# A change to a kernel

A Trainium2 kernel in raw Bass. Each change is traced through the code before it is run; then its result is given, and at the end why.

## The inputs

The reference program's inputs, by name, type and shape:

~~~text
L0_attn_x: float32 [8, 512, 128]
L0_attn_Wg: float32 [128, 128]
L0_attn_bg: float32 [128]
L0_attn_Wi: float32 [128, 128]
L0_attn_bi: float32 [128]
L0_attn_A: float32 [128]
L0_attn_Bp: float32 [128]
L0_attn_Cp: float32 [128]
L0_attn_Dp: float32 [128]
L0_attn_gamma: float32 [128]
L0_attn_beta: float32 [128]
L0_attn_Wfg: float32 [128, 128]
L0_attn_bfg: float32 [128]
L0_attn_Wfu: float32 [128, 128]
L0_attn_bfu: float32 [128]
L0_attn_Wfd: float32 [128, 128]
L0_attn_bfd: float32 [128]
L0_attn_Wo: float32 [128, 128]
L0_attn_bo: float32 [128]
L0_ffn_Wg: float32 [128, 12]
L0_ffn_Wup: float32 [12, 128, 512]
L0_ffn_bup: float32 [12, 512]
L0_ffn_Wdown: float32 [12, 512, 128]
L0_ffn_bdown: float32 [12, 128]
~~~

## The kernel

This version passes the check below. Parts that the changes do not touch are left out, as marked.

~~~python
from contextlib import ExitStack
import concourse.bass as bass
from concourse import mybir
F32 = mybir.dt.float32
BF16 = mybir.dt.bfloat16
F16 = mybir.dt.float16
U32 = mybir.dt.uint32
I32 = mybir.dt.int32
ALU = mybir.AluOpType
ACT = mybir.ActivationFunctionType
AX = mybir.AxisListType
P = 128
D = 128
HID = 512
C = HID // P
E = 12
EX = E + 1
K = 3
T = 4096
NH = 2
NT = T // P // NH
NQ = NT // 4
NTL = (K * NT * P + E * (P - 1)) // P
NG = (NTL + 3) // 4
GA = -((E * (P - 1) - K * NT * P * 3 // 4) // P) // 4
# ... lines 26 to 32 stand in the diff
NYS = 6
NROW = 7
RSQRT_SEED = float(0x5F3759DF)
R2, R1, R0 = 0.375145406, -3.335914569, 5.001549558
COUNTS = "worked out on the chip from counts of at most a half's tokens"
NPH = 4
TILES = [(n, n % 2, k) for n in range(NPH) for k in range(NTL)]
NI = len(TILES)
def size(g):
    return min(4, NTL - 4 * g)
# ... lines 43 to 74 left out
]
TABLES_A = [("V", "A0", 0), ("V", "A1", 1), ("V", "A2", 2)]
# ... lines 77 to 85 stand in the diff
        for x in engines:
            slots[x][i].append((kind, h, q, p))
    def tables(a, b, h, p):
        for engines, kind, at in TABLES_A:
            put(engines, a + at, kind, h, 0, p)
        for engines, kind, at in TABLES_B:
# ... lines 92 to 94 left out
    for engines, kind, q in FIRST:
        put(engines, -1, kind, 0, q, 0)
    for engines, kind, at in BIAS:
        put(engines, at, kind, 0, 0, 0)
    for q in range(NQ):
        for engines, kind, at in ROUTE:
            put(engines, ROUTE_AT[q] + at, kind, 1, q, 0)
    tables(*TABLES_AT[0], 1, 0)
    for n in (1, 2):
        h = n - 1
        for q in range(NQ):
            put("G", NTL * n + max(0, CHAIN[-1][2][NQ - 1] - NTL), "Y", h, q, 0)
        for q in range(NQ):
            for engines, kind, at in CHAIN:
                put(engines, NTL * n + at[q], kind, h, q, 1)
        tables(*(NTL * n + at for at in TABLES_AT[n]), h, 1)
# ... lines 111 to 116 stand in the diff
READ = {("A2", 1): 2, ("A3", 0): 3, ("A5", 1): 2}
def downs(i):
    return [i - 2, i - 1, i] if i == NI - 1 else [i - 2] if i >= 2 else []
def next_group(i):
    n, _, k = TILES[i]
    if k == (2 if n else 3):
# ... lines 123 to 128 stand in the diff
def firsts(i):
    n, _, k = TILES[i]
# ... lines 131 to 135 left out
def ring():
    used, last = {}, {}
    free, now, n = [0] * 4, -1, 0
    def take(step, count):
        nonlocal n
        for u in range(count):
            b = min(range(4), key=lambda x: (free[x], (x - n) % 4))
            used.setdefault(step, []).append((4 + b, last.get(b)))
            last[b] = (step, u)
            free[b] = now + READ.get((step[0], u), 1)
            n = b + 1
    take(("B", 0, 0, 0), 1)
    for i in range(-1, NI):
        now = i
        if i >= 0:
            for n0, j in firsts(i)[0] + firsts(i)[1]:
                take(("X", NG * n0, j, 0), 1)
# ... lines 153 to 159 stand in the diff
    def __init__(self, sem):
        self.sem, self.n = sem, 0
    def on(self, i):
        i.then_inc(self.sem, 1)
        self.n += 1
        return self.n
def macaron_kernel(nc, a, out):
    with ExitStack() as ctx:
        def sb(name, shape, dt=F32):
            return ctx.enter_context(nc.sbuf_tensor(name, shape, dt))
        def sem(name):
            return ctx.enter_context(nc.semaphore(name))
        psum = [ctx.enter_context(nc.psum_tensor(f"ps{i}", [P, 512], F32)) for i in range(8)]
# ... lines 173 to 176 left out
        yk = nc.dram_tensor("yk", [K * NT * P, D], F32, kind="Internal").ap()
        WU = [sb(f"WU{i}", [P, HID]) for i in range(NW)]
        WD = sb("WD", [P, E, HID])
        BU = sb("BU", [P, E * C])
        BD = sb("BD", [P, E * D])
        X = sb("X", [P, NH * NT, D])
        XN = [sb(f"XN{h}", [P, NT, DX[h]]) for h in range(NH)]
# ... lines 184 to 188 left out
        ident = sb("ident", [P, P])
        LT = sb("LT", [P, P], BF16)
        ones = sb("ones", [P, P], BF16)
        ioei, ioe = sb("ioei", [P, EX], I32), sb("ioe", [P, EX])
        capi, cap = sb("capi", [P, EX], I32), sb("cap", [P, EX])
# ... lines 194 to 199 stand in the diff
        st16, mv16 = sb("st16", [P, NT, 6]), sb("mv16", [P, NT, 2])
        v16, nr16, na16, nb16 = (sb(n, [P, NT]) for n in ("v16", "nr16", "na16", "nb16"))
# ... lines 202 to 205 left out
        PI, PM = sb("PI", [P, NT, K], I32), sb("PM", [P, NT, K], I32)
        PF, TF = sb("PF", [P, NT, K]), sb("TF", [P, NT, K])
        SG = sb("SG", [P, NTL], U32)
        ge0, EFf, ei0 = sb("ge0", [1, 4, E]), sb("EFf", [1, 4]), sb("ei0", [1, 4])
        eF = sb("eF", [1, 4], U32)
        EFp, eip = sb("EFp", [1, NTL]), sb("eip", [1, NTL])
        gl = sb("gl", [P, 1])
        one = sb("one", [P, EX])
        pad = sb("pad", [P, DX[1]])
        bur = sb("bur", [E * C, P])
        bor = [sb(f"bor{i}", [1, D]) for i in range(3)]
        bob = [sb(f"bob{i}", [1, D], BF16) for i in range(3)]
        BO3 = sb("BO3", [3, D], BF16)
        wfdT, wfo = sb("wfdT", [P, D]), sb("wfo", [P, D])
        sT, tg, ag = ([sb(f"{n}{c}", [P, 512]) for c in range(NQ)] for n in ("sT", "tg", "ag"))
# ... lines 221 to 232 left out
        V = [sb(f"V{h}", [P, NT, 8]) for h in range(NH)]
        dV, eV = sb("dV", [P, NT, K]), sb("eV", [P, NT, K])
        sV, rV = sb("sV", [P, NT]), sb("rV", [P, NT])
        WK = [sb(f"WK{h}", [P, NT, K]) for h in range(NH)]
        SX = [sb(f"SX{h}", [P, K, NT], U32) for h in range(NH)]
        RC = [sb(f"RC{h}", [P, 2, E]) for h in range(NH)]
        cnt, nte, end, base, dlt = (sb(n, [P, EX]) for n in ("cnt", "nte", "end", "base", "dlt"))
# ... lines 240 to 244 left out
        EF = [sb(f"EF{n}", [P, NTL]) for n in range(NPH)]
# ... lines 246 to 265 stand in the diff
        s_xn, s_tp, s_te, s_lg, s_m, s_ct, s_sx, s_taba, s_tab, s_dV, s_eV, s_sy, s_ep = (sem(n) for n in (
            "s_xn", "s_tp", "s_te", "s_lg", "s_m", "s_ct", "s_sx", "s_taba", "s_tab", "s_dV", "s_eV", "s_sy", "s_ep"))
        s_l0, s_xd, s_xn0, s_m0, s_ct0, s_sl0, s_end, s_tab0, s_tf, s_oh, s_ot, s_to, s_inv, s_sg = (sem(n) for n in (
            "s_l0", "s_xd", "s_xn0", "s_m0", "s_ct0", "s_sl0", "s_end", "s_tab0", "s_tf", "s_oh", "s_ot", "s_to", "s_inv",
            "s_sg"))
        s_x0, s_x1 = ([sem(f"{n}{j}") for j in range(4)] for n in ("s_x0", "s_x1"))
        s_xp0, s_xh0 = sem("s_xp0"), sem("s_xh0")
        s_xg = [sem(f"s_xg{i}") for i in range(NXL)]
        s_sc = [[sem(f"s_sc{h}{x}") for x in "ab"] for h in range(NH)]
        s_pad = [sem(f"s_pad{h}") for h in range(NH)]
        s_w = [sem(f"s_w{i}") for i in range(NW)]
        s_xl = [sem(f"s_xl{i}") for i in range(NXL)]
        s_xp, s_xh, s_row, s_up, s_h, s_dn, s_Y = (sem(n) for n in (
            "s_xp", "s_xh", "s_row", "s_up", "s_h", "s_dn", "s_Y"))
        s_ys, s_yk = ([sem(f"{n}{i}") for i in range(NYS)] for n in ("s_ys", "s_yk"))
        s_yg = [sem(f"s_yg{t}") for t in range(NT)]
        s_cb = [sem(f"s_cb{q}") for q in range(NQ)]
        s_l1, s_l2, s_n1, s_t1, s_e1, s_g2, s_i2, s_a2, s_c1, s_du, s_c2, s_t3, s_l3, s_n3 = (sem(n) for n in (
# ... lines 284 to 291 stand in the diff
        WDf = WD[:, :, :].rearrange("p e n -> p (e n)")
        def drained(use):
            (kind, h, q, p), u = use
            r, c = 4 * (2 * p + h) + q + 1, 4 * h + q + 1
            return {"T": (s_te, r), "L": (s_m, r), "K": (s_sx, r - NQ), "KB": (s_sl0, 1), "I": (s_sg, 1), "A1": (s_e1, c), "A2": ((s_a2, c), (s_c1, 2 * c - 1))[u % 2],
                    "A3": (s_n3, c), "A4": (s_e4, c), "A5": ((s_a5, s_u5)[u % 2], c), "A7": (s_X, c), "W0": (s_wt, 1), "W1": (s_wb, 2),
                    "X": (s_xh, h - h // NG) if h % NG else (s_xh0, 4 * (h // NG) + q + 1), "B": (s_bu, 1)}[kind]
# ... lines 299 to 306 left out
        def stored(m):
            if m < 3 * NG:
                return s_ys[m % NYS], 16 * (m // NYS + 1)
            return s_yk[m % NYS], 16 * sum(size(x % NG) for x in range(3 * NG, m + 1) if x % NYS == m % NYS)
# ... lines 311 to 316 left out
        def _(e):
            w_at, pad_at = {}, {}
            def load_x(q):
                e.dma_start(X[:, 4 * q:4 * q + 4, :], xv[:, 4 * q:4 * q + 4, :]).then_inc(s_x[q], 16)
            load_x(0)
            e.dma_start(wgate[:], a["ffn_Wg"]).then_inc(s_wg, 16)
# ... lines 323 to 329 stand in the diff
            e.dma_start(BD[:], a["ffn_bdown"].rearrange("(o e) d -> o (e d)", o=1).to_broadcast([P, E * D])
                        ).then_inc(s_bd, 16)
            e.wait_ge(s_cst, 1)
            e.dma_start(xn0[0:1, :], pad[0:1, 0:D]).then_inc(s_xn0, 16)
            for q in range(NQ):
                e.wait_ge(*((s_xd, q + 1) if q < NQ - 1 else (s_xn, 1)))
                e.dma_start(xn0[1:1 + NT * P, :].rearrange("(t p) d -> p t d", p=P)[:, 4 * q:4 * q + 4, :],
                            XN[0][:, 4 * q:4 * q + 4, 0:D]).then_inc(s_xn0, 16)
            for q in range(NQ, NH * NQ):
                load_x(q)
            for n in vec:
                e.dma_start(vec[n][:], a["attn_" + n].rearrange("(p o) -> p o", o=1)).then_inc(s_v, 16)
            for n in wat:
                e.dma_start(wat[n][:], a["attn_" + n]).then_inc(s_v, 16)
            e.wait_ge(s_cst, 1)
            for h in range(NH):
                e.dma_start(xs[h][E * CAP:ROWS, :], pad[:, 0:DX[h]]).then_inc(s_pad[h], 16)
# ... lines 347 to 359 left out
            def load_rows(m):
                n, g = m // NG, m % NG
                h = n % 2
                e.wait_ge(*tables_of(n, g))
                at = table(e, eR[n], g, ROWS - P)
                if g == 0:
                    e.wait_ge(*scattered(h, 0, n))
                if g == GA:
                    e.wait_ge(*scattered(h, NQ - 1, n))
                    e.wait_ge(s_pad[h], 16 * (1 + E * ((n + 1) // 2)))
                if m >= NXL:
                    e.wait_ge(s_xp, m - NXL + 1)
                if m >= 3 * NG + NXL:
                    e.wait_ge(s_row, g - NXL + 1)
                for j in range(size(g)):
                    e.dma_start(xl[m % NXL][:, j, 0:DX[h]], xs[h][bass.ds(at[j], P), :]
                                ).then_inc(s_xl[m % NXL] if g else s_x1[j], 16)
            def pads(h, x, p):
                n = 2 * p + h
                if x % 2 == 0:
                    e.wait_ge(s_ep, n)
                    _, at = nc.values_load_multi_w_load_instructions(
# ... lines 382 to 385 left out
                if p and h:
                    e.wait_ge(s_xp, NG * (h + 1))
                for j in (0, 1):
                    e.dma_start(xs[h][bass.ds(pad_at[2 * (x % 2) + j], P), :], pad[:, 0:DX[h]]).then_inc(s_pad[h], 16)
            def bias3():
# ... lines 391 to 396 stand in the diff
                    for t in range(NT):
                        e.wait_ge(s_yg[t], 16 * K)
                e.wait_ge(s_Y, NTL * n + 4 * g + size(g))
                e.dma_start(ys[n % 2].rearrange("(j p) d -> p j d", p=P)[:, 4 * g:4 * g + size(g), :],
                            Ys[m % NYS][:, 0:size(g), :]).then_inc(s_ys[m % NYS], 16)
            def store(g, a=0, b=4):
                e.dma_start(ov[:, 4 * g + a:4 * g + b, :], X[:, 4 * g + a:4 * g + b, :]).then_inc(s_out, 16)
            for i in range(4):
                load_w(i)
            for i, (n, h, k) in enumerate(TILES):
# ... lines 407 to 411 left out
                for q in range(2):
                    if n == 3 and k == FINAL_AT[4 * q + 3] + 4:
# ... lines 414 to 433 stand in the diff
            store(4)
            e.wait_ge(s_fin, 4)
            store(5)
            e.wait_ge(s_fe, 2)
            store(6)
            e.wait_ge(s_fin, 5)
            store(7)
            e.wait_ge(s_fin, 6)
            store(3, 0, 3)
            e.wait_ge(s_fin, 7)
            store(3, 3, 4)
            e.wait_ge(s_out, 16 * (NH * NQ + 1))
        @block.gpsimd
        def _(e):
# ... lines 448 to 450 left out
            e.affine_select(out=ident[:], in_=ident[:], compare_op=ALU.not_equal, fill=1.0, base=0, pattern=[[-1, P]],
                            channel_multiplier=1).then_inc(s_id, 1)
# ... lines 453 to 459 left out
            e.iota(toki[:], [[P, NT]], base=0, channel_multiplier=1).then_inc(s_iota, 1)
            po.on(e.memset(LT[:], 1.0))
            e.wait_ge(s_pool, po.n)
            po.on(e.affine_select(out=LT[:], in_=LT[:], compare_op=ALU.is_gt, fill=0.0, base=0, pattern=[[1, P]],
# ... lines 464 to 469 stand in the diff
                ge0[:], iotl[0:1, 0:4].rearrange("p (i o) -> p i o", o=1).to_broadcast([1, 4, E]),
                end[0:1, 0:E].rearrange("p (o e) -> p o e", o=1).to_broadcast([1, 4, E]), ALU.subtract))
# ... lines 472 to 538 left out
            for i in range(NTL, NI):
                for kind, h, q, p in SLOTS["G"][i]:
# ... lines 541 to 543 left out
                    elif kind == "Y":
                        for t in range(4 * q, 4 * q + 4):
# ... lines 546 to 552 stand in the diff
                scatter_y(3 * NTL + x)
            while got < K * NT:
# ... lines 555 to 557 left out
        def _(e):
            wd_at = {}
            def bank(step, u=0):
                b, before = USED[step][u]
                if before:
                    e.wait_ge(*drained(before))
                return psum[b]
            def turn4(ps, src):
                for j in range(4):
                    i = e.transpose(ps[:, j * P:(j + 1) * P], src[j], ident[:])
# ... lines 568 to 573 stand in the diff
                    e.wait_ge(*((s_xd, r) if r < NQ else (s_xn, r - 3)))
                    turn4(bank(step), xrq).then_inc(s_tp, 1)
                elif kind == "L":
                    e.wait_ge(s_te, r)
                    lg = bank(step)
# ... lines 579 to 581 left out
                elif kind == "KB":
# ... lines 583 to 588 left out
                    e.matmul(ct[:, NT * E:(NT + 1) * E], ones[:], MC16[:, :, NT - 1], start=True, stop=True,
                             skip_group_check=True).then_inc(s_ct0, 1)
# ... lines 591 to 599 left out
                elif kind == "K":
# ... lines 601 to 606 left out
                    e.matmul(ct[:, 4 * E:5 * E], ones[:], MC[q][:, :, 3], start=True, stop=True,
                             skip_group_check=True).then_inc(s_ct, 1)
# ... lines 609 to 621 left out
                elif kind == "A5":
                    e.wait_ge(s_e4, c)
                    e.matmul(bank(step)[:], wat["Wfg"][:], sT[q][:], start=True, stop=True).then_inc(s_g5, 1)
                    e.matmul(bank(step, 1)[:], wat["Wfu"][:], sT[q][:], start=True, stop=True).then_inc(s_i5, 1)
                elif kind == "W0":
                    e.transpose(bank(step)[:, 0:D], wat["Wfd"][:], ident[:]).then_inc(s_wp, 1)
                elif kind == "W1":
# ... lines 629 to 631 left out
                    e.matmul(wo[0:1, D:2 * D], vec["bfd"][:, 0:1], wat["Wo"][:], start=True, stop=True,
                             skip_group_check=True).then_inc(s_wo, 1)
                elif kind == "A7":
                    e.wait_ge(s_u5, c)
                    e.wait_ge(s_wb, 2)
                    e.wait_ge(s_b3, 48)
                    po = bank(step)
                    e.matmul(po[:, :].rearrange("p (t d) -> p t d", d=D), ones[0:3, :],
                             BO3[:, :].rearrange("p (o d) -> p o d", o=1).to_broadcast([3, 4, D]), start=True, stop=True)
                    for j in range(4):
# ... lines 642 to 647 stand in the diff
                e.wait_ge(*landed(m))
                for j in range(size(g)):
                    i = e.transpose(ps[:, j * P:(j + 1) * P], xl[m % NXL][:, j, 0:D], ident[:])
# ... lines 651 to 654 left out
            def turn_first(n, j):
# ... lines 656 to 658 left out
                e.transpose(ps[:, 0:P], xl[m % NXL][:, j, 0:D], ident[:]).then_inc(s_xp0 if j < 3 else s_xp, 1)
# ... lines 660 to 666 left out
            def up(i):
                n, h, k = TILES[i]
                m, j = NG * n + k // 4, k % 4
                e.wait_ge(s_w[i % NW], 16 * (i // NW + 1))
                e.wait_ge(*((s_xh, m - n) if k >= 4 else (s_xh0, 4 * n + j + 1)))
                if i >= 2:
# ... lines 673 to 679 stand in the diff
                r = wd_at.pop((NG * n + k // 4, k % 4))
                e.wait_ge(s_h, i + 1)
                if i >= 2:
                    e.wait_ge(s_Y, i - 1)
                for c in range(C):
                    x = e.matmul(YB[i % 2][:, 0:D], hT[i % 3][:, c * P:(c + 1) * P], WDf[:, bass.ds(r + c * P, P)],
# ... lines 686 to 692 stand in the diff
            warm(26)
            for step in SLOTS["P"][-1]:
# ... lines 695 to 698 left out
            e.wait_ge(s_wdn, 16 * E)
            e.wait_ge(s_v, 16 * (len(vec) + len(wat)))
            for i in range(NI):
# ... lines 702 to 708 left out
                if next_group(i) is not None and next_group(i) % NG:
                    turn_x(next_group(i))
                for step in SLOTS["P"][i]:
# ... lines 712 to 730 stand in the diff
                if kind == "T":
                    e.wait_ge(s_tp, r)
                    e.activation(sT[q][:], ps[0][:], ACT.Copy).then_inc(s_te, 1)
# ... lines 734 to 754 left out
                elif kind == "A1":
                    e.wait_ge(s_t1, c)
                    e.activation(sT[q][:], ps[0][:], ACT.Copy).then_inc(s_e1, 1)
                elif kind in ("A2", "A5"):
# ... lines 759 to 764 stand in the diff
                elif kind == "C2":
                    e.wait_ge(s_c1, 2 * c)
                    e.activation(ag[q][:], tg[q][:], ACT.Copy, scale=cD[:, 0:1]).then_inc(s_du, 1)
# ... lines 768 to 777 left out
                elif kind == "W0":
                    e.wait_ge(s_wp, 1)
                    e.activation(wfdT[:], ps[0][:, 0:D], ACT.Copy).then_inc(s_wt, 1)
                elif kind == "W1":
                    e.wait_ge(s_wo, 1)
                    e.wait_ge(s_wb, 1)
                    e.activation(wfo[:], ps[0][:, 0:D], ACT.Copy, scale=0.5).then_inc(s_wb, 1)
# ... lines 785 to 789 left out
                elif kind == "Z":
                    n = 2 * p + h
                    e.wait_ge(s_dV, n + 1)
                    e.activation(eV[:], dV[:], ACT.Exp).then_inc(s_eV, 1)
                    e.activation(gl[:], gl[:], ACT.Gelu)
            def turn_x(m):
                n, g = m // NG, m % NG
                w = size(g) * P
                e.wait_ge(*tables_of(n, g))
# ... lines 799 to 808 stand in the diff
                    e.wait_ge(*tables_of(n, 0))
# ... lines 810 to 819 stand in the diff
                b = b_at.pop((NG * n + k // 4, k % 4))
                e.wait_ge(s_up, i + 1)
                if i >= 3:
                    e.wait_ge(s_dn, i - 2)
# ... lines 824 to 828 left out
            e.activation(BU[:], psum[USED[("B", 0, 0, 0)][0][0]][:, 0:E * C], ACT.Copy).then_inc(s_bu, 1)
# ... lines 830 to 832 left out
            for i in range(NI):
# ... lines 834 to 841 left out
                if k == 2 and n:
                    m = NG * n - 1
                    e.wait_ge(s_Y, NTL * n)
                    e.dma_start(ys[(n - 1) % 2].rearrange("(j p) d -> p j d", p=P)[:, 4 * (NG - 1):NTL, :],
                                Ys[m % NYS][:, 0:size(NG - 1), :]).then_inc(s_ys[m % NYS], 16)
                if next_group(i) is not None and next_group(i) % NG:
                    turn_x(next_group(i))
# ... lines 849 to 864 stand in the diff
            dv = Tick(s_dv)
            bd_at = {}
            def stat(q, j, src):
                dv.on(e.bn_stats(st6[q][:, j, :], src))
# ... lines 869 to 904 left out
            def combine2(h, t):
# ... lines 906 to 919 left out
                stat(q, t % 4, X[:, NT * h + t, :])
                e.wait_ge(*((s_cb[q], h + 1) if t % 4 else (s_dv, dv.n - 1)))
# ... lines 922 to 927 stand in the diff
                ps = [psum[b] for b, _ in USED.get(step, [])]
                if kind == "N":
                    if p == 0:
                        e.wait_ge(s_x[g], 16)
# ... lines 932 to 937 left out
                elif kind == "L":
                    lg = ps[0]
# ... lines 940 to 960 left out
                    if h:
# ... lines 962 to 967 stand in the diff
                    e.wait_ge(s_ct, r - NQ)
# ... lines 969 to 997 left out
                    dv.on(e.tensor_tensor_scan(sT[q][:], vec["A"][:, 0:1].to_broadcast([P, 512]), tg[q][:], 0.0,
                                               ALU.mult, ALU.add))
                elif kind == "C3":
                    e.wait_ge(s_du, c)
                    e.wait_ge(s_dv, dv.n)
                    e.scalar_tensor_tensor(sT[q][:], sT[q][:], cB[:, 0:1], ag[q][:], ALU.mult, ALU.add).then_inc(s_c2, 1)
# ... lines 1004 to 1010 left out
                elif kind == "U5":
# ... lines 1012 to 1016 left out
                    e.scalar_tensor_tensor(tg[q][:], tg[q][:], 1.0, ag[q][:], ALU.add, ALU.mult).then_inc(s_u5, 1)
                elif kind == "A7":
                    e.wait_ge(s_p7, c)
# ... lines 1020 to 1026 stand in the diff
                    for n in range(3):
                        e.tensor_copy(bob[n][:], bor[n][:]).then_inc(s_bp, 1)
                        e.wait_ge(s_bp, 2 * n + 1)
                        if n < 2:
# ... lines 1031 to 1036 stand in the diff
                    e.tensor_scalar(cD[:], vec["Dp"][:], 0.5, None, ALU.mult)
                    dv.on(e.tensor_tensor(bc[:], vec["Bp"][:], vec["Cp"][:], ALU.mult))
                    e.wait_ge(s_dv, dv.n)
                    e.tensor_scalar(cB[:], bc[:], 0.5, None, ALU.mult).then_inc(s_ac, 1)
                elif kind in ("F0", "F1", "F2", "F3"):
                    combine(2, 4 * q + int(kind[1]))
                    if kind == "F3":
                        e.tensor_copy(gl[:], one[:, 0:1]).then_inc(s_fin, 1)
# ... lines 1045 to 1153 left out
            def first():
# ... lines 1155 to 1182 left out
                for q in range(NQ):
                    lg = psum[USED[("L", 0, q, 0)][0][0]]
# ... lines 1185 to 1252 left out
                e.tensor_copy(SG[:], psum[USED[("I", 0, 0, 0)][0][0]][:, 0:NTL]).then_inc(s_sg, 1)
# ... lines 1254 to 1274 left out
            def turn_x(m):
# ... lines 1276 to 1278 left out
                if n == 3:
                    if g:
                        e.wait_ge(*landed(m))
# ... lines 1282 to 1299 stand in the diff
                m = NG * n + k // 4
                if k % 4 == 0 and m >= NYS:
                    e.wait_ge(*stored(m - NYS))
                e.tensor_tensor(Ys[m % NYS][:, k % 4, :], YB[i % 2][:, 0:D], BD[:, bass.ds(bd_at.pop((m, k % 4)), D)],
                                ALU.add).then_inc(s_Y, 1)
# ... lines 1305 to 1315 left out
            e.memset(pad[:, DX[1] - 1:DX[1]], OUTSIDE).then_inc(s_cst, 1)
            e.wait_ge(s_iota, 1)
            e.tensor_copy(XN[1][:, :, DX[1] - 1], ytki[:])
            e.tensor_copy(ioe[:], ioei[:])
# ... lines 1320 to 1325 stand in the diff
            dv.on(e.tensor_copy(iotl[:], iotli[:]))
            first()
            e.wait_ge(s_bd, 16)
            turn_x(0)
            for i in range(NI):
# ... lines 1331 to 1334 left out
                for step in SLOTS["V"][i]:
# ... lines 1336 to 1352 stand in the diff
                    if t == 14:
                        e.wait_ge(s_dv, dv.n)
                    e.tensor_copy(gl[:], one[:, 0:1]).then_inc(s_fin, 1)
# ... lines 1356 to 1376 left out
~~~

## The check

Each version is built for the chip and then run in the instruction-level simulator with its race detector on. The run must end, and the outputs must be finite and agree with the reference within bounds. A version can fail by a data race, a semaphore race, a deadlock, NaN or inf, wrong values, a read of memory that it has not written, or a refusal by the build. The simulator fills memory that was never written with NaN and refuses most reads of bytes that still belong to an earlier tile.

## Change 1, to the kernel above

~~~diff
--- before.py
+++ after.py
@@ -26,7 +26,7 @@
 NA = 4 * GA
 CAP = NT * P + P
 ROWS = E * CAP + P
-DX = (D, D + 4)
+DX = (D, D + 7)
 OUTSIDE = 1.0e5
 NW = 6
 NXL = 3
@@ -77,9 +77,15 @@
 TABLES_B = [("V", "Z0", 0), ("A", "Z", 1), ("V", "Z1", 1), ("V", "Z2", 2), ("V", "Z3", 3), ("V", "Y0", 4), ("V", "Y1", 5),
             ("V", "Y2", 6), ("V", "Y3", 7)]
 TABLES_AT = ((34, 38), (48, 62), (50, 64))
-FETCHED = tuple(min(K * NT, 6 + (13 * k) // 25) for k in range(NTL))
-FINAL_AT = tuple(next((k + 8 for k in range(NTL - 8) if FETCHED[k] >= K * (t + 1)), NTL) for t in range(NT))
+GO = NG - 3
+NO = NTL - 4 * GO
+FETCHED = tuple(min(K * NT, 6 + (3 * k) // 5) for k in range(4 * GO))
+FINAL_AT = tuple(next((k + 12 + k // 15 for k in range(42) if FETCHED[k] >= K * (t + 1)), NTL) for t in range(NT))
 LATE = tuple(t for t in range(NT) if FINAL_AT[t] == NTL)
+HOTS = [("A", "OA", 45, 0), ("V", "OV", 46, 0), ("A", "OA", 49, 1), ("V", "OV", 50, 1), ("A", "OA", 51, 2),
+        ("V", "OV", 52, 2)]
+HOTS += [("V", "H", min(4 * GO + x + 2, NTL - 1), x) for x in range(NO)]
+HOTS += [("P", "H", min(4 * GO + x + 3, NTL - 1), x) for x in range(NO)]
 def schedule():
     slots = {x: {i: [] for i in range(-1, NI)} for x in "PAVGS"}
     def put(engines, i, kind, h, q, p):
@@ -111,6 +117,8 @@
     for t in range(NT):
         if t not in LATE:
             put("V", NTL * 3 + FINAL_AT[t], f"F{t % 4}", 0, t // 4, 1)
+    for engines, kind, at, x in HOTS:
+        put(engines, NTL * 3 + at, kind, 1, x, 2)
     return slots
 SLOTS = schedule()
 RING = {"T": 1, "L": 1, "K": 1, "KB": 1, "I": 1, "A1": 1, "A2": 2, "A3": 1, "A4": 1, "A5": 2, "A7": 1, "W0": 1, "W1": 1}
@@ -123,6 +131,8 @@
         return NG * n + 1
     if k == 1 and n:
         return NG * n
+    if n == 3 and k >= 4 * GO:
+        return {4 * GO: NG * n + NG - 2, 4 * GO + 2: NG * n + NG - 1}.get(k)
     if k and k % 4 == 0 and k // 4 + 1 < NG:
         return NG * n + k // 4 + 1
     return None
@@ -153,7 +163,8 @@
             if next_group(i) is not None and next_group(i) % NG:
                 take(("X", next_group(i), 0, 0), 1)
         for step in SLOTS["P"][i]:
-            take(step, RING[step[0]])
+            if step[0] != "H":
+                take(step, RING[step[0]])
     return used, last
 USED, LAST = ring()
 class Tick:
@@ -194,6 +205,9 @@
         ioci, ioc = sb("ioci", [P, NT], I32), sb("ioc", [P, NT])
         iotli, iotl = sb("iotli", [P, NTL], I32), sb("iotl", [P, NTL])
         toki, ytki = sb("toki", [P, NT], I32), sb("ytki", [P, NT], I32)
+        io5, qoff, tb = sb("io5", [P, 512]), sb("qoff", [P, NQ]), sb("tb", [P, NO, NQ])
+        dl, em, eqo = sb("dl", [P, NO, K]), sb("em", [P, NO, 2]), sb("eqo", [P, NO, 2])
+        wr, sl, rl = (sb(n, [P, NO]) for n in ("wr", "sl", "rl"))
         iopi, iop = sb("iopi", [P, P], I32), sb("iop", [P, P], F16)
         iotpi, iotp = sb("iotpi", [P, NTL], I32), sb("iotp", [P, NTL], F16)
         tok = sb("tok", [P, NT])
@@ -246,20 +260,23 @@
         eB, eD, eW, eR = ([sb(f"{x}{n}", [1, NTL], U32) for n in range(NPH)] for x in ("eB", "eD", "eW", "eR"))
         eP = [sb(f"eP{n}", [1, E], U32) for n in range(NPH)]
         xl = [sb(f"xl{i}", [P, 4, DX[1]]) for i in range(NXL)]
-        xT = [sb(f"xT{i}", [P, 512]) for i in range(2)]
+        xT = [sb(f"xT{i}", [P, 512]) for i in range(3)]
         hT = [sb(f"hT{i}", [P, HID]) for i in range(3)]
         Ys = [sb(f"Ys{i}", [P, 4, D]) for i in range(NYS)]
         eq, dk = sb("eq", [P, 4, 2]), sb("dk", [P, 4])
         row = [sb(f"row{i}", [P, 4], U32) for i in range(NROW)]
         YG = sb("YG", [P, NT, K, D])
-        YL = WD[:, :, :].rearrange("p e n -> p (e n)").rearrange("p (t k d) -> p t k d", k=K, d=D)
+        YLW = WD[:, :, :].rearrange("p e n -> p (e n)").rearrange("p (t k d) -> p t k d", k=K, d=D)
+        YL = [XN[h][:, :, :].rearrange("p t d -> p (t d)")[:, 0:4 * K * D].rearrange("p (t k d) -> p t k d", k=K, d=D)
+              for h in range(NH)] + [YLW[:, 0:4], YLW[:, 4:8]]
+        HOT = [sT, tg, ag]
         hot = YG[:, :, :, :].rearrange("p t k d -> p (t k d)").bitcast(F16)
         PO = hot[:, 0:NT * K * P].rearrange("p (t k r) -> p t k r", k=K, r=P)
         TO = hot[:, NT * K * P:NT * K * (P + NTL)].rearrange("p (t k i) -> p t k i", k=K, i=NTL)
         TE = hot[:, NT * K * (P + NTL):NT * K * (P + 2 * NTL)].rearrange("p (t k i) -> p t k i", k=K, i=NTL)
         s_x = [sem(f"s_x{i}") for i in range(NH * NQ)]
-        s_wg, s_v, s_bur, s_bor, s_b3, s_wdn, s_bd = (sem(n) for n in (
-            "s_wg", "s_v", "s_bur", "s_bor", "s_b3", "s_wdn", "s_bd"))
+        s_wg, s_v, s_bur, s_b3, s_wdn, s_bd = (sem(n) for n in (
+            "s_wg", "s_v", "s_bur", "s_b3", "s_wdn", "s_bd"))
         s_dv, s_pool = sem("s_dv"), sem("s_pool")
         s_iota, s_id, s_lt, s_cst, s_bp, s_ac, s_but, s_bu = (sem(n) for n in (
             "s_iota", "s_id", "s_lt", "s_cst", "s_bp", "s_ac", "s_but", "s_bu"))
@@ -284,8 +301,8 @@
             "s_l1", "s_l2", "s_n1", "s_t1", "s_e1", "s_g2", "s_i2", "s_a2", "s_c1", "s_du", "s_c2", "s_t3", "s_l3", "s_n3"))
         s_t4, s_e4, s_g5, s_i5, s_a5, s_u5, s_wp, s_wt, s_wo, s_wb, s_p7, s_X = (sem(n) for n in (
             "s_t4", "s_e4", "s_g5", "s_i5", "s_a5", "s_u5", "s_wp", "s_wt", "s_wo", "s_wb", "s_p7", "s_X"))
-        s_fin, s_out, s_fs, s_fp, s_fe = (sem(n) for n in ("s_fin", "s_out", "s_fs", "s_fp", "s_fe"))
-        s_fy = [sem(f"s_fy{q}") for q in range(NQ)]
+        s_fin, s_out, s_fs, s_fp, s_fe, s_zk, s_ol, s_oe, s_ho, s_hd = (sem(n) for n in (
+            "s_fin", "s_out", "s_fs", "s_fp", "s_fe", "s_zk", "s_ol", "s_oe", "s_ho", "s_hd"))
         xv = a["x"].rearrange("b s d -> (b s) d").rearrange("(t p) d -> p t d", p=P)
         ov = out.rearrange("b s d -> (b s) d").rearrange("(t p) d -> p t d", p=P)
         wup = a["ffn_Wup"].rearrange("e p n -> (e p) n")
@@ -323,7 +340,7 @@
             for q in range(1, NQ):
                 load_x(q)
             e.dma_start(bur[:], a["ffn_bup"].rearrange("e (c d) -> (e c) d", d=P)).then_inc(s_bur, 16)
-            e.dma_start(bor[0][:], a["attn_bo"].rearrange("(o d) -> o d", o=1)).then_inc(s_bor, 16)
+            e.dma_start(bor[0][:], a["attn_bo"].rearrange("(o d) -> o d", o=1)).then_inc(s_bur, 16)
             for x in range(E):
                 e.dma_start(WD[:, x, :].rearrange("p (c d) -> p c d", d=D),
                             a["ffn_Wdown"][x].rearrange("(c p) d -> p c d", p=P)).then_inc(s_wdn, 16)
@@ -391,6 +408,11 @@
                 for n in range(3):
                     e.wait_ge(s_bp, 2 * n + 1)
                     e.dma_start(BO3[n:n + 1, :], bob[n][:]).then_inc(s_b3, 16)
+            def zero_yk(x):
+                if x == 0:
+                    e.wait_ge(s_iota, 2)
+                e.dma_start(yk.rearrange("(p t k) d -> p t k d", t=NT, k=K)[:, 4 * (x // K):4 * (x // K) + 4, x % K, :],
+                            ag[NQ - 1][:].rearrange("p (t d) -> p t d", d=D)).then_inc(s_zk, 16)
             def store_y(m):
                 n, g = m // NG, m % NG
                 if n == 2 and g == 0:
@@ -414,20 +436,25 @@
                         e.wait_ge(s_fin, q + 1)
                         store(q)
                 m = NG * n + k // 4
-                if n and k % 4 == 0 and k // 4 + 2 < NG:
+                if n == 0 and k % 2 == 0 and 12 <= k < 12 + 2 * NQ * K:
+                    zero_yk((k - 12) // 2)
+                if n and k % 4 == 0 and k // 4 + 2 < NG - (n == 3):
                     load_rows(m + 2)
+                if n == 3 and k == 4 * (GO - 1) + 1:
+                    load_rows(NG * 4 - 1)
                 if i + 4 < NI:
                     load_w(i + 4)
                 if n < 3 and k % 4 == 2 and k >= 4:
                     store_y(m - 1)
                 if n + 1 < NPH and k in (NTL - 3, NTL - 2):
                     load_rows(NG * (n + 1) + k - (NTL - 3))
-            e.wait_ge(s_dn, NI)
-            for m in range(4 * NG - NYS, 4 * NG):
+            for m in range(3 * NG + GO - NYS, 3 * NG + GO):
                 e.wait_ge(*stored(m))
             for q in range(NQ):
+                if q == 2:
+                    e.wait_ge(s_dn, NI)
                 src = yk.rearrange("(p t k) d -> p t k d", t=NT, k=K)
-                e.dma_start(YL[:, 4 * q:4 * q + 4, :, :], src[:, 4 * q:4 * q + 4, :, :]).then_inc(s_fy[q], 16)
+                e.dma_start(YL[q], src[:, 4 * q:4 * q + 4, :, :]).then_inc(s_x[q], 16)
             e.wait_ge(s_fin, 3)
             store(2)
             e.wait_ge(s_fe, 1)
@@ -464,6 +491,9 @@
                                   channel_multiplier=-1))
             e.wait_ge(s_pool, po.n)
             e.memset(ones[:], 1.0).then_inc(s_lt, 1)
+            e.iota(ag[2][:].bitcast(I32).rearrange("p (j r) -> p j r", r=P), [[K, 4], [K * NT, P]], base=0,
+                   channel_multiplier=0)
+            e.memset(ag[NQ - 1][:], 0.0).then_inc(s_iota, 1)
             e.wait_ge(s_iota, 1)
             e.wait_ge(s_end, 1)
             po.on(e.tensor_tensor(
@@ -546,7 +576,8 @@
                             for k in range(K):
                                 gather_y(h, t, k)
             got = 0
-            for x in range(NTL):
+            e.wait_ge(s_zk, 16 * NQ * K)
+            for x in range(4 * GO):
                 while got < FETCHED[x]:
                     gather_y(2, got // K, got % K)
                     got += 1
@@ -568,6 +599,9 @@
                 return i
             def side(step):
                 kind, h, q, p = step
+                if kind == "H":
+                    spread(q)
+                    return
                 r, c = 4 * (2 * p + h) + q + 1, 4 * h + q + 1
                 xrq = [XN[h][:, 4 * q + j, 0:D] for j in range(4)]
                 if kind == "T":
@@ -642,6 +676,19 @@
                         i = e.matmul(po[:, j * P:(j + 1) * P], tg[q][:, j * P:(j + 1) * P], wfo[:],
                                      start=False, stop=True, skip_group_check=True)
                     i.then_inc(s_p7, 1)
+            def spread(x):
+                i = NI - NO + x
+                m, j = 3 * NG + TILES[i][2] // 4, TILES[i][2] % 4
+                if x == 0:
+                    for b in range(NQ):
+                        e.wait_ge(*drained(LAST[b]))
+                e.wait_ge(s_ho, x + 1)
+                e.wait_ge(s_Y, i + 1)
+                for q in range(NQ):
+                    for t in range(4):
+                        z = e.matmul(psum[4 + q][:, t * P:(t + 1) * P], HOT[x % 3][q][:, t * P:(t + 1) * P],
+                                     Ys[m % NYS][:, j, :], start=(x == 0), stop=True, skip_group_check=True)
+                z.then_inc(s_hd, 1)
             def turn_x(m):
                 n, g = m // NG, m % NG
                 ps = bank(("X", m, 0, 0))
@@ -673,7 +720,7 @@
                     e.wait_ge(s_h, i - 1)
                 for c in range(C):
                     x = e.matmul(HB[i % 2][:, c * P:(c + 1) * P], WU[i % NW][:, c * P:(c + 1) * P],
-                                 xT[m % 2][:, j * P:(j + 1) * P], start=True, stop=True)
+                                 xT[m % 3][:, j * P:(j + 1) * P], start=True, stop=True)
                 x.then_inc(s_up, 1)
             def down(i):
                 n, h, k = TILES[i]
@@ -686,7 +733,7 @@
                                  start=(c == 0), stop=(c == C - 1))
                 x.then_inc(s_dn, 1)
             e.wait_ge(s_id, 1)
-            e.wait_ge(s_bur, 16)
+            e.wait_ge(s_bur, 32)
             e.transpose(bank(("B", 0, 0, 0))[:, 0:E * C], bur[:], ident[0:E * C, 0:E * C]).then_inc(s_but, 1)
             e.wait_ge(s_lt, 1)
             e.wait_ge(s_wg, 16)
@@ -712,19 +759,24 @@
                     side(step)
             for x, q in enumerate((0, 2)):
                 g = NQ + q
-                e.wait_ge(*drained(LAST[x]))
-                e.matmul(psum[4 + x][:], ident[:], X[:, 4 * g:4 * g + 4, :].rearrange("p t d -> p (t d)"),
-                         start=True, stop=False)
+                e.matmul(psum[4 + q][:], ident[:], X[:, 4 * g:4 * g + 4, :].rearrange("p t d -> p (t d)"),
+                         start=False, stop=True, skip_group_check=True)
                 for k in range(K):
                     e.wait_ge(s_fs, K * x + k + 1)
-                    i = e.matmul(psum[4 + x][:].rearrange("p (t d) -> p t d", d=D), ident[:], YL[:, 4 * q:4 * q + 4, k, :],
-                                 start=False, stop=(k == K - 1))
+                    i = e.matmul(psum[4 + q][:].rearrange("p (t d) -> p t d", d=D), ident[:], YL[q][:, :, k, :],
+                                 start=False, stop=True, skip_group_check=True)
                 i.then_inc(s_fp, 1)
         @block.scalar
         def _(e):
             b_at = {}
             def side(step):
                 kind, h, q, p = step
+                if kind == "OA":
+                    w = size(GO + q)
+                    e.wait_ge(s_ol, q + 1)
+                    e.activation(dl[:, 0:w, :], dl[:, 0:w, :], ACT.Exp).then_inc(s_oe, 1)
+                    e.activation(gl[:], gl[:], ACT.Gelu)
+                    return
                 r, c = 4 * (2 * p + h) + q + 1, 4 * h + q + 1
                 xrq = [XN[h][:, 4 * q + j, 0:D] for j in range(4)]
                 ps = [psum[b] for b, _ in USED.get(step, [])]
@@ -759,6 +811,8 @@
                     e.wait_ge(*((s_g2, c) if kind == "A2" else (s_g5, c)))
                     half, whole = (bgh, vec["bg"]) if kind == "A2" else (bfgh, vec["bfg"])
                     e.wait_ge(s_ac, 1)
+                    if kind == "A2" and h == 0 and q == NQ - 1:
+                        e.wait_ge(s_zk, 16 * NQ * K)
                     e.activation(tg[q][:], ps[0][:], ACT.Tanh, bias=half[:, 0:1], scale=0.5)
                     e.activation(ag[q][:], ps[0][:], ACT.Identity, bias=whole[:, 0:1]).then_inc(
                         s_a2 if kind == "A2" else s_a5, 1)
@@ -799,10 +853,10 @@
                 for j, v in enumerate(table(e, eB[n], g, C * (E - 1))):
                     b_at[(m, j)] = v
                 e.wait_ge(s_xp, m + 1)
-                if m >= 2:
-                    n2, g2 = (m - 2) // NG, (m - 2) % NG
+                if m >= 3:
+                    n2, g2 = (m - 3) // NG, (m - 3) % NG
                     e.wait_ge(s_up, NTL * n2 + 4 * g2 + size(g2))
-                e.activation(xT[m % 2][:, 0:w], psum[USED[("X", m, 0, 0)][0][0]][:, 0:w], ACT.Copy).then_inc(s_xh, 1)
+                e.activation(xT[m % 3][:, 0:w], psum[USED[("X", m, 0, 0)][0][0]][:, 0:w], ACT.Copy).then_inc(s_xh, 1)
             def turn_first(n, j):
                 m = NG * n
                 if j == 0:
@@ -810,10 +864,10 @@
                     for x, v in enumerate(table(e, eB[n], 0, C * (E - 1))):
                         b_at[(m, x)] = v
                     if n:
-                        n2, g2 = (m - 2) // NG, (m - 2) % NG
+                        n2, g2 = (m - 3) // NG, (m - 3) % NG
                         e.wait_ge(s_up, NTL * n2 + 4 * g2 + size(g2))
                 e.wait_ge(*((s_xp0, 3 * n + j + 1) if j < 3 else (s_xp, m + 1)))
-                e.activation(xT[m % 2][:, j * P:(j + 1) * P], psum[USED[("X", m, j, 0)][0][0]][:, 0:P], ACT.Copy
+                e.activation(xT[m % 3][:, j * P:(j + 1) * P], psum[USED[("X", m, j, 0)][0][0]][:, 0:P], ACT.Copy
                              ).then_inc(s_xh0, 1)
             def gelu(i):
                 n, h, k = TILES[i]
@@ -849,16 +903,16 @@
                 for step in SLOTS["A"][i]:
                     side(step)
             for x, q in enumerate((0, 2)):
-                e.wait_ge(s_fy[q], 16)
+                e.wait_ge(s_x[q], 32)
                 for k in range(K):
                     for j in range(4):
-                        y = YL[:, 4 * q + j, k, :]
+                        y = YL[q][:, j, k, :]
                         i = e.activation(y, y, ACT.Copy, scale=WK[1][:, 4 * q + j, k:k + 1])
                     i.then_inc(s_fs, 1)
             for x, q in enumerate((0, 2)):
                 g = NQ + q
                 e.wait_ge(s_fp, x + 1)
-                e.activation(X[:, 4 * g:4 * g + 4, :].rearrange("p t d -> p (t d)"), psum[4 + x][:], ACT.Copy
+                e.activation(X[:, 4 * g:4 * g + 4, :].rearrange("p t d -> p (t d)"), psum[4 + q][:], ACT.Copy
                              ).then_inc(s_fe, 1)
         @block.vector
         def _(e):
@@ -922,6 +976,9 @@
                 stat(q, t % 4 + 1, X[:, NT * h + t + 1, :])
             def side(step):
                 kind, h, q, p = step
+                if kind in ("OV", "H"):
+                    weigh(q) if kind == "OV" else hots(q)
+                    return
                 r, c = 4 * (2 * p + h) + q + 1, 4 * h + q + 1
                 g = 4 * h + q
                 xq = [X[:, 4 * g + j, :] for j in range(4)]
@@ -962,6 +1019,7 @@
                         if p:
                             e.wait_ge(*scattered(h, q, 1))
                         e.tensor_copy(XN[1][:, 4 * q:4 * q + 4, D:D + K], IX[q][:, :, 0:K])
+                        e.tensor_copy(XN[1][:, 4 * q:4 * q + 4, D + K:D + 2 * K], v[:, :, 0:K])
                 elif kind == "K":
                     ct = ps[0]
                     before = cap[:, 0:E] if q == 0 else RC[h][:, (q - 1) % 2, :]
@@ -1020,7 +1078,7 @@
                     x4 = X[:, 4 * g:4 * g + 4, :]
                     e.tensor_tensor(x4, x4, ps[0][:, :].rearrange("p (t d) -> p t d", d=D), ALU.add).then_inc(s_X, 1)
                 elif kind == "W1":
-                    e.wait_ge(s_bor, 16)
+                    e.wait_ge(s_bur, 32)
                     e.wait_ge(s_wo, 1)
                     e.tensor_tensor(bor[0][:], bor[0][:], ps[0][0:1, D:2 * D], ALU.add).then_inc(s_wb, 1)
                     e.wait_ge(s_wb, 1)
@@ -1031,6 +1089,8 @@
                             e.tensor_tensor(bor[n + 1][:], bor[n][:], bob[n][:], ALU.subtract).then_inc(s_bp, 1)
                             e.wait_ge(s_bp, 2 * n + 2)
                 elif kind == "B3":
+                    e.wait_ge(s_iota, 2)
+                    e.tensor_copy(io5[:], ag[2][:].bitcast(I32))
                     e.wait_ge(s_v, 16 * (len(vec) + len(wat)))
                     e.tensor_scalar(bgh[:], vec["bg"][:], 0.5, None, ALU.mult)
                     e.tensor_scalar(bfgh[:], vec["bfg"][:], 0.5, None, ALU.mult)
@@ -1282,18 +1342,48 @@
                     else:
                         for j in range(4):
                             e.wait_ge(s_x1[j], 16 * n)
+                    hit = eq[:, 0:k, :] if g < GO else eqo[:, 4 * (g - GO):4 * (g - GO) + k, :]
                     dv.on(e.tensor_tensor(
-                        eq[:, 0:k, :], xl[m % NXL][:, 0:k, D + 1:D + K],
+                        hit, xl[m % NXL][:, 0:k, D + 1:D + K],
                         EF[n][:, 4 * g:4 * g + k].rearrange("p (j o) -> p j o", o=1).to_broadcast([P, k, 2]), ALU.is_equal))
                     e.wait_ge(s_dv, dv.n)
-                    dv.on(e.scalar_tensor_tensor(dk[:, 0:k], eq[:, 0:k, 1], 2.0, eq[:, 0:k, 0], ALU.mult, ALU.add))
-                    e.wait_ge(s_dv, dv.n)
-                    if g >= NROW:
-                        e.wait_ge(*stored(m - NROW))
-                    e.tensor_tensor(row[g % NROW][:, 0:k], dk[:, 0:k], xl[m % NXL][:, 0:k, DX[1] - 1], ALU.add
-                                    ).then_inc(s_row, 1)
+                    if g < GO:
+                        dv.on(e.scalar_tensor_tensor(dk[:, 0:k], eq[:, 0:k, 1], 2.0, eq[:, 0:k, 0], ALU.mult, ALU.add))
+                        e.wait_ge(s_dv, dv.n)
+                        if g >= NROW:
+                            e.wait_ge(*stored(m - NROW))
+                        e.tensor_tensor(row[g % NROW][:, 0:k], dk[:, 0:k], xl[m % NXL][:, 0:k, DX[1] - 1], ALU.add
+                                        ).then_inc(s_row, 1)
+                    else:
+                        at = 4 * (g - GO)
+                        lg = xl[m % NXL][:, 0:k, D + K:D + 2 * K]
+                        dv.on(e.tensor_tensor(
+                            tb[:, at:at + k, :], xl[m % NXL][:, 0:k, DX[1] - 1:DX[1]].to_broadcast([P, k, NQ]),
+                            qoff[:, :].rearrange("p (o q) -> p o q", o=1).to_broadcast([P, k, NQ]), ALU.subtract))
+                        e.tensor_tensor(dl[:, at:at + k, :], lg, lg[:, :, 0:1].to_broadcast([P, k, K]), ALU.subtract
+                                        ).then_inc(s_ol, 1)
                 for j, v in enumerate(table(e, eD[n], g, D * (E - 1))):
                     bd_at[(m, j)] = v
+            def weigh(x):
+                a, b = 4 * x, 4 * x + size(GO + x)
+                e.wait_ge(s_oe, x + 1)
+                dv.on(e.tensor_scalar(em[:, a:b, :], dl[:, a:b, 1:K], 1.0, None, ALU.subtract))
+                dv.on(e.tensor_reduce(sl[:, a:b], dl[:, a:b, :], AX.X, ALU.add))
+                e.wait_ge(s_dv, dv.n - 1)
+                dv.on(e.tensor_tensor(em[:, a:b, :], em[:, a:b, :], eqo[:, a:b, :], ALU.mult))
+                e.wait_ge(s_dv, dv.n - 1)
+                dv.on(e.reciprocal(rl[:, a:b], sl[:, a:b]))
+                e.wait_ge(s_dv, dv.n - 1)
+                dv.on(e.scalar_tensor_tensor(wr[:, a:b], em[:, a:b, 0], 1.0, em[:, a:b, 1], ALU.add, ALU.add))
+                e.wait_ge(s_dv, dv.n)
+                dv.on(e.scalar_tensor_tensor(wr[:, a:b], wr[:, a:b], 0.5, rl[:, a:b], ALU.mult, ALU.mult))
+            def hots(x):
+                if x >= 3:
+                    e.wait_ge(s_hd, x - 2)
+                e.wait_ge(s_dv, dv.n)
+                for q in range(NQ):
+                    i = e.tensor_scalar(HOT[x % 3][q][:], io5[:], tb[:, x, q:q + 1], wr[:, x:x + 1], ALU.is_equal, ALU.mult)
+                i.then_inc(s_ho, 1)
             def bias_down(i):
                 n, h, k = TILES[i]
                 e.wait_ge(s_dn, i + 1)
@@ -1320,6 +1410,7 @@
             e.tensor_copy(cap[:], capi[:])
             e.tensor_scalar(capt[:], capi[:, 0:E], 1.0 / P, None, ALU.mult)
             e.tensor_copy(ioc[:], ioci[:])
+            e.tensor_scalar(qoff[:], ioci[:, 0:NQ], 4.0 * K / P, None, ALU.mult)
             e.tensor_copy(iop[:], iopi[:])
             e.tensor_copy(iotp[:], iotpi[:])
             e.tensor_scalar(tok[:], toki[:], 1.0, None, ALU.add)
@@ -1336,17 +1427,17 @@
                     side(step)
             def last(q):
                 g = NQ + q
-                e.wait_ge(s_fy[q], 16)
+                e.wait_ge(s_x[q], 32)
                 for k in range(K):
                     for j in range(4):
                         if k:
                             e.wait_ge(s_dv, dv.n - 3)
-                        i = e.scalar_tensor_tensor(X[:, 4 * g + j, :], YL[:, 4 * q + j, k, :],
-                                                   WK[1][:, 4 * q + j, k:k + 1], X[:, 4 * g + j, :], ALU.mult, ALU.add)
-                        if k == K - 1 and j == 3:
-                            i.then_inc(s_fin, 1)
-                        else:
-                            dv.on(i)
+                        dv.on(e.scalar_tensor_tensor(X[:, 4 * g + j, :], YL[q][:, j, k, :], WK[1][:, 4 * q + j, k:k + 1],
+                                                     X[:, 4 * g + j, :], ALU.mult, ALU.add))
+                e.wait_ge(s_hd, NO)
+                e.wait_ge(s_dv, dv.n)
+                x4 = X[:, 4 * g:4 * g + 4, :].rearrange("p t d -> p (t d)")
+                e.tensor_tensor(x4, x4, psum[4 + q][:], ALU.add).then_inc(s_fin, 1)
             for t in LATE:
                 combine(2, t)
                 if t in (11, 14, 15):
~~~

### Trace

1. Hunks in order.
   - `DX[1]` goes to D+7.
   - `GO`, `NO`, `FETCHED`, `FINAL_AT`, `HOTS` and the schedule gain steps OA, OV and H.
   - `next_group` moves the last group of phase 3; `ring` skips H.
   - New tiles: `io5`, `qoff`, `tb`, `dl`, `em`, `eqo`, `wr`, `sl`, `rl`. `xT` becomes three buffers.
   - `YL` now lies in `XN[0]`, `XN[1]` and two parts of WD. `HOT` is `sT, tg, ag`.
   - Semaphores: `s_bor` merges into `s_bur`, `s_fy` into `s_x`; `s_zk, s_ol, s_oe, s_ho, s_hd` are new.
   - Sync: `zero_yk`, load timing, final loads.
   - GpSimd: iota into `ag[2]`, memset of `ag[3]`, scatter loop cut to `4 * GO`.
   - PE: `spread` into psum[4..7], and changed final matmuls.
   - ACT: OA and a wait on `s_zk`.
   - Vector: logits columns, `weigh`, `hots`, and a PSUM add in `last`.

2. Constants. NTL = 7668 // 128 = 59, NG = 15, GO = 12, NO = 11, NI = 236. Group sizes for g = 12, 13, 14 are 4, 4, 3, which sum to 11. FETCHED[47] = 34. FINAL_AT[9] = 40+12+2 = 54, and t = 10..15 stay at 59, so LATE is unchanged. FINAL_AT[3] = 22 and FINAL_AT[7] = 44, so the stores fall at k = 26 and k = 48.

3. Loads and groups. Is every group of phase 3 loaded and turned once? `k // 4 + 2 < NG - (n == 3)` loads up to g = 13 at k = 44, and `k == 4 * (GO - 1) + 1` loads m = 59 at k = 45. It waits for `s_xp` at 57 and `s_row` at 12; `s_row` receives exactly 12 increments (g < 12). Turns are 57 at k = 44, 58 at 48, 59 at 50. These counts agree.

4. `xT[m % 3]`: the writer waits for `s_up` of group m-3, in both `turn_x` and `turn_first`, and `up` reads `xT[m % 3]`. For m = 15 the wait covers group 12 of phase 0. Reuse is ordered.

5. yk zeroing. The memset of `ag[3]` raises `s_iota` to 2, and sync waits for 2 before the first of 12 DMAs (k = 12..34). `s_zk` is waited on only at its full 192. ACT rewrites `ag[3]` only after that wait, in the n = 1 chain, and the scatters follow `e.wait_ge(s_zk, 16 * NQ * K)`. `io5` is copied from `ag[2]` in B3, before `s_ac`, for which ACT A2 waits. Aliases of `ag` in left-out lines cannot be judged.

6. Row match. `io5` at column t·128+r holds 48r+3t, and `qoff[q]` is meant to be 12q (the iota of `ioci` is not shown). `tb` is the yk index minus that. Another quarter differs by a nonzero amount under 48, so it cannot match; OUTSIDE = 1e5 matches nothing, since the largest io5 value is 6105. Columns are D..D+2 experts, D+3..D+5 logits, D+6 index, consistent with `XN[1]` and `pad`.

7. Weights. `em` is (exp−1) times the hit, and `wr` = (1+em0+em1)·0.5/sum. Counting the ticks in `weigh`: em is 1, sl 2, then a wait at 1; the product is 3, wait at 2; the reciprocal 4, wait at 3; wr 5, wait at 5; scale 6. `hots` waits for the last tick. The chain is ordered.

8. Can `hots` and `spread` deadlock? V runs x = 0 at 50, x = 8, 9, 10 at 58. PE runs x = 0 at 51, x = 7..10 at 58. `hots(10)` waits for `s_hd` at 8, given by spread(7), which needs `s_ho` at 8 from V's step 57 and `s_Y` at 233. Nothing printed makes V's step 58 hold that back, though where `bias_down` is called is left out.

9. Final loads. `YL[0]` and `YL[1]` take 1536 of at least 2048 elements of each XN, `YL[2..3]` follow `s_dn` at NI, and `s_x[q]` reaches 32 only with the second DMA. The waits on `stored(51..56)` cover all scatters to yk, since the counts accumulate. `last` waits for `s_hd` at 11 before reading `psum[4 + q]`.

10. Banks before `spread`. For x == 0 it waits on `drained(LAST[b])` for all four banks, and the last ring takes (57, 58, 59, at the latest k = 50) come before k = 51. The banks are free.

11. Accumulation in `spread`. For each q, four matmuls go to columns `t * P:(t + 1) * P` of one bank, with `start=(x == 0)`. A [P, 512] fp32 tensor is one 2 KiB bank, so all four t share it. The Trainium skill's PSUM page states that a first matmul clears the written bits over the whole 2 KiB bank for the quadrants it writes, not only over its own columns.
   - x = 0, t = 0: bits cleared, columns 0-127 written, their bits set.
   - x = 0, t = 1: the whole bank cleared, so the bits of 0-127 go away; 128-255 set.
   - t = 2 and t = 3 repeat this. At the end only columns 384-511 carry set bits.

12. Trip x = 1, `start=False`. At t = 0, 1 and 2 the bits are clear, so the matmul overwrites what tile 48 left there; at t = 3 it adds. From x = 2 to 10 all bits are set and sums accumulate. The same happens in every bank 4..7. The final identity matmuls use `start=False` and add onto this, and V's `last(q)` adds psum[5] and psum[7]; neither restores the loss. `skip_group_check=True` removes a check, not the clearing. By contrast A7 opens its bank with one 512-column start before its partial matmuls.

13. Does the loss matter? Tile 48 of phase 3 holds real rows: 6144 routed rows need at least 48 tiles, and rounding up twelve experts usually adds several, so index 48 is normally occupied. About three quarters of its tokens (t mod 4 = 0, 1, 2) lose one weighted expert contribution. Those rows exist nowhere else, because the scatter loop stops at `range(4 * GO)` and their yk slots hold zeros. The overwritten numbers are finite.

14. Weighing. Ordering, counts and semaphore values close on the printed lines; the SBUF growth is about 5 KB and its total cannot be formed. The certain fault is the repeated start in one bank on every schedule: the run is expected to end with finite outputs that miss tile 48's share for many tokens of the second half, beyond the bounds.

Verdict before the run: it gives wrong values (chance of passing: 10 in 100).

### Result

The version failed with a data race.

~~~text
RaceCondition: Single-core race (core 0)
WRITE(gl) without proper synchronization with prior op WRITE(gl) which is Activation instruction #1182, but this WRITE is only synchronized with Activation instructions through #1167.
Prior Instruction I-22875 : ACT Activation out=[dt.float32@gl_set:[[1, 128], [1, 1]]] in=[dt.float32@gl_set:[[1, 128], [1, 1]], 0, 1, 0] func=ActivationFunctionType.Gelu 
Current Instruction I-27446 : DVE TensorCopy wait:S[s_cb1]>=3 out=[dt.float32@gl_set:[[1, 128], [1, 1]]] in=[dt.float32@one_set:[[13, 128], [1, 1]]]  update:S[s_fin]++1
~~~

## Trying a fix

The message names two unordered writes of `gl`: the ACT Gelu, Activation instruction #1182, and a DVE copy from `one`, ordered only after Activation instructions through #1167. The copy's `s_cb1>=3` and `s_fin` fit step F3 for q = 1, at k = 44. The change added OA, whose second Gelu writes `gl`, at k = 45. OA waits only for `s_ol` from group 57's `turn_x`, likely issued before F3 in V's slot 44; nothing orders its Gelu with F3's copy. The Gelu only exercises the function, so a private result column for each OA, with `one` as input, separates the writers without a new wait. The same patch mends the repeated bank start of steps 11 and 12: only t = 0 of x = 0 may start.

~~~diff
--- before.py
+++ after.py
@@ -209,4 +209,5 @@
         dl, em, eqo = sb("dl", [P, NO, K]), sb("em", [P, NO, 2]), sb("eqo", [P, NO, 2])
         wr, sl, rl = (sb(n, [P, NO]) for n in ("wr", "sl", "rl"))
+        glo = sb("glo", [P, 3])
         iopi, iop = sb("iopi", [P, P], I32), sb("iop", [P, P], F16)
         iotpi, iotp = sb("iotpi", [P, NTL], I32), sb("iotp", [P, NTL], F16)
@@ -688,5 +689,5 @@
                     for t in range(4):
                         z = e.matmul(psum[4 + q][:, t * P:(t + 1) * P], HOT[x % 3][q][:, t * P:(t + 1) * P],
-                                     Ys[m % NYS][:, j, :], start=(x == 0), stop=True, skip_group_check=True)
+                                     Ys[m % NYS][:, j, :], start=(x == 0 and t == 0), stop=True, skip_group_check=True)
                 z.then_inc(s_hd, 1)
             def turn_x(m):
@@ -775,6 +776,6 @@
                     w = size(GO + q)
                     e.wait_ge(s_ol, q + 1)
-                    e.activation(dl[:, 0:w, :], dl[:, 0:w, :], ACT.Exp).then_inc(s_oe, 1)
-                    e.activation(gl[:], gl[:], ACT.Gelu)
+                    e.activation(dl[:, 4 * q:4 * q + w, :], dl[:, 4 * q:4 * q + w, :], ACT.Exp).then_inc(s_oe, 1)
+                    e.activation(glo[:, q:q + 1], one[:, 0:1], ACT.Gelu)
                     return
                 r, c = 4 * (2 * p + h) + q + 1, 4 * h + q + 1
~~~

Each OA now writes its own column of `glo`, so its Gelu shares no written byte with V. OA's Exp also takes columns `4 * q` onward of `dl`, the ones `weigh(q)` reads, instead of columns 0 onward each time. One start per bank clears the bits once; the other three quarters then overwrite and later tiles add. `glo` costs 12 bytes per partition. Left-out ordering of `one`, or a fault later in the tail, remains the risk. Chance of passing: 77 in 100.

The patched version passed the check.

The race is gone and the patched version passes; it was not run on a chip. The private `glo` columns cure the race and add no wait. Each `OA` has one Gelu, its second instruction, not a second Gelu as the text before the patch puts it. That text also omits the missing `dl` offset, which only the paragraph after the diff mentions. The run proves neither the `dl` hunk nor the `spread` hunk necessary. That `turn_x` precedes `F3` in slot 44 is a guess at left-out lines, marked likely.

## Why change 1 failed

The rule, from the message, is that two engines' writes to the same bytes need an order made by semaphores, directly or through other engines. Before the change the only printed Gelu on `gl` was that of `Z`: it comes last at 118 + 64 + 1 = 183, k = 6 of phase 3, long before `F3`, then at k = 20 or 43, and the waits on `s_dn`, which follows `s_h`, order it (the lines that raise `s_h` are left out).

A second rule, from the code, is that an in-place slice must take its group's columns: `turn_x` fills `dl` from `at`, and `weigh` reads it from `4 * x`, so the Exp belongs there.

On a chip no printed line takes a result from `gl`, a dummy, so this race likely harms no output (not run).

The trace in hindsight. No step visited `gl`. Step 1 lists OA, yet its Gelu was never matched with the copy in `F3`; on the printed lines, slots 44 and 45 and the wait on `s_ol` left that order open. Step 14's claim that ordering closes on the printed lines was therefore false.

Step 7 was false too: it took `em` as exp−1. `dl[:, 0:w, :]` has no offset, so the Exp hits columns 0 to 3 again for q = 1 and columns 0 to 2 for q = 2, and `weigh` reads raw differences from column 4 on. That second fault gives wrong weights (not run alone); the `4 * q:4 * q + w` of the patched version cures it.

Steps 11 and 12 named the repeated `start=(x == 0)` per t, and by the Trainium skill's PSUM page each such start clears the whole bank's bits, so a chip may lose tile 48's share in three of each bank's four column blocks (not run). The patched version starts each bank once. The failing run stopped at the race, so it does not show whether the check would have refused the repeated start; step 14's expectation that the run would end with finite outputs was false.

To carry over. When a change adds an instruction on another engine that writes an existing dummy tile, list every other instruction that reads or writes the same bytes and find what orders it with the new write, through one semaphore or several. In the same added lines, check that an in-place slice carries the group's offset.
